# A change to a kernel

A Trainium2 kernel in raw Bass. Each change is traced through the code before it is run; then its result is given, and at the end why.

## The inputs

From the reference program:

~~~python
kernel_name = 'mk_dlrm_tower_d1_rec_r8_8e6c21'
~~~

The reference program's inputs, by name, type and shape:

~~~text
r_dense_features: float32 [2048, 128]
ids: int32 [2048, 26]
tbl_0: float32 [12500, 128]
tbl_1: float32 [1250, 128]
tbl_2: float32 [12500, 128]
tbl_3: float32 [125000, 128]
tbl_4: float32 [12500, 128]
tbl_5: float32 [12500, 128]
tbl_6: float32 [1000, 128]
tbl_7: float32 [1250, 128]
tbl_8: float32 [1250, 128]
tbl_9: float32 [1000, 128]
tbl_10: float32 [1250, 128]
tbl_11: float32 [12500, 128]
tbl_12: float32 [1250, 128]
tbl_13: float32 [12500, 128]
tbl_14: float32 [12500, 128]
tbl_15: float32 [1000, 128]
tbl_16: float32 [1000, 128]
tbl_17: float32 [1000, 128]
tbl_18: float32 [1000, 128]
tbl_19: float32 [12500, 128]
tbl_20: float32 [1000, 128]
tbl_21: float32 [1250, 128]
tbl_22: float32 [1000, 128]
tbl_23: float32 [1250, 128]
tbl_24: float32 [1250, 128]
tbl_25: float32 [1000, 128]
W_top1: float32 [607, 512]
b_top1: float32 [512]
W_top2: float32 [512, 256]
b_top2: float32 [256]
W_top3: float32 [256, 1]
~~~

## The kernel

This version passes the check below. Parts that the changes do not touch are left out, as marked.

~~~python
from contextlib import ExitStack
import concourse.bass as bass
from concourse import mybir
F32 = mybir.dt.float32
F32R = mybir.dt.float32r
I32 = mybir.dt.int32
ALU = mybir.AluOpType
ACT = mybir.ActivationFunctionType
P = 128
LOOKED_UP = (6, 9, 15, 16, 17, 18, 20, 22, 25)
GATHERED = tuple(f for f in range(26) if f not in LOOKED_UP)
FEATURES = 1 + len(GATHERED) + len(LOOKED_UP)
ROWS = 1 + len(GATHERED)
LOOKUPS = len(LOOKED_UP)
PAIRS = FEATURES * (FEATURES - 1) // 2
LATER = FEATURES - 1
BANK = 512
TILES = 4
CHUNK = TILES * P
GROUP = 4
GROUPS = P // GROUP
TALL = GROUP * FEATURES
QUAD = 32
ACROSS = (GROUP - 1) * QUAD + QUAD - 4
TURN = BANK // P
TURNS = -(-ROWS // TURN)
UNIT = 8
UNITS = GROUPS // UNIT
COLS_TURNS = -(-LATER // TURN)
K_PAIRS = 3
PK = PAIRS // K_PAIRS
K1 = 1 + K_PAIRS
K_ROWS = 8
HOTS = LOOKUPS * K_ROWS
H1_SLOTS = 2
HOT_SLOTS = 4
ID_SLOTS = 2
RING_ROWS = 44
RING_TILES = 3
BLOCKS = {
    **{("unit", t, u): 4 for t in range(1, TILES) for u in range(UNITS)},
# ... lines 42 to 44 left out
FIRST_HOTS = ("unit", 0, 2)
LATE = 6
assert sum(BLOCKS.values()) == HOTS and sum(n for step, n in BLOCKS.items() if step[0] == "unit") == LATE * K_ROWS
STEPS = ([("unit", t, u) for t in range(TILES) for u in range(UNITS)] + [("columns", g) for g in range(COLS_TURNS)]
         + [("pairs", k) for k in range(K_PAIRS)] + [("layer1", n) for n in range(4)])
LAYER2_AFTER = ((), (0,), (), (1, 2))
DMA = 16
SPREAD = 112
def offset(row):
    return row * FEATURES - row * (row + 1) // 2
def turn_range(g):
    return g * TURN, min((g + 1) * TURN, ROWS)
def turns_before(u, awaited):
    if awaited and u >= UNITS - 1:
        return range(TURNS - 1, TURNS - 1 + (u == UNITS))
    return range(-(-u * TURNS // UNITS), min(-(-(u + 1) * TURNS // UNITS), TURNS))
def turns_until(row):
    return row // ROWS * TURNS + row % ROWS // TURN + 1
def blocks_before(step):
    return sum(BLOCKS.get(before, 0) for before in STEPS[:STEPS.index(step)])
def blocks_after(*step):
    return range(blocks_before(step), blocks_before(step) + BLOCKS.get(step, 0))
def hots_after(*step):
    ahead = [min(n + HOT_SLOTS, HOTS) for n in (blocks_before(step), blocks_before(step) + BLOCKS.get(step, 0))]
    if STEPS.index(step) <= STEPS.index(FIRST_HOTS):
        return range(ahead[1] if step == FIRST_HOTS else 0)
    return range(ahead[0], ahead[1])
def dlrm_tower(nc, dense, ids, ids_t, tables, w1, b1, w2, b2, w3, out):
    B, D = dense.shape
    H1, H2 = w1.shape[1], w2.shape[1]
    N1, N2 = H1 // P, H2 // P
    chunks = B // CHUNK
    RK = tables[LOOKED_UP[0]].shape[0] // K_ROWS
    assert D == P and PK * K_PAIRS == PAIRS and B % CHUNK == 0
    assert all(tables[f].shape[0] == RK * K_ROWS for f in LOOKED_UP) and K_ROWS % HOT_SLOTS == 0
    first_pair, dense_again = D, D + PAIRS
    ALL_TURNS, ALL_UNITS = TILES * TURNS, TILES * UNITS
    COLS_STEPS = (-(-COLS_TURNS // 2), COLS_TURNS // 2)
    with ExitStack() as ctx:
        def sb(name, shape, dt=F32):
            return ctx.enter_context(nc.sbuf_tensor(name, shape, dt))
        def sem(name):
            return ctx.enter_context(nc.semaphore(name))
        ident = sb("ident", [P, P])
        w1_hi = sb("w1_hi", [P, K1, H1], F32R)
        w1_lo = sb("w1_lo", [P, K1, H1], F32R)
        w2_hi = sb("w2_hi", [P, N1, H2], F32R)
        w2_lo = sb("w2_lo", [P, N1, H2], F32R)
# ... lines 93 to 95 left out
        table_hi = sb("table_hi", [RK, LOOKUPS, K_ROWS, D], F32R)
        table_lo = sb("table_lo", [RK, LOOKUPS, K_ROWS, D], F32R)
        row_number_int = sb("row_number_int", [RK, K_ROWS], I32)
        index = sb("index", [P, chunks * TILES, 26], I32)
        rows = sb("rows", [P, RING_ROWS, D])
        turned = sb("turned", [P, 2, GROUPS, TALL])
        table_ids = sb("table_ids", [P, ID_SLOTS, CHUNK], I32)
        one_hot = sb("one_hot", [RK, HOT_SLOTS, CHUNK], F32R)
        looked_up = sb("looked_up", [P, LOOKUPS, CHUNK])
        input_hi = sb("input_hi", [P, K1, CHUNK], F32R)
        input_lo = sb("input_lo", [P, K1, CHUNK], F32R)
        gram = sb("gram", [P, TILES * GROUPS, LATER])
        h1_hi = sb("h1_hi", [P, H1_SLOTS, CHUNK], F32R)
        h1_lo = sb("h1_lo", [P, H1_SLOTS, CHUNK], F32R)
        pairs = turned[:, (TILES - 1) % 2].rearrange("p i f -> p (i f)")[:, 0:GROUP * PAIRS].rearrange("p (q f) -> p q f", q=GROUP)
        late_room = gram[:].rearrange("p a f -> p (a f)")
        h2 = late_room[:, 0:N2 * CHUNK].rearrange("p (n b) -> p n b", n=N2)
        y = late_room[0:1, N2 * CHUNK:(N2 + 1) * CHUNK]
        y_unit = N2 * CHUNK // (UNIT * LATER)
        raw = [room[0:RK, n * K_ROWS * D:(n + 1) * K_ROWS * D]
               for room in (looked_up[:, 0:LOOKUPS - 2].rearrange("p s b -> p (s b)"), turned[:].rearrange("p a i f -> p (a i f)"))
               for n in range(room.shape[1] // (K_ROWS * D))][0:LOOKUPS]
        w1_raw = gram[:].rearrange("p a f -> p (a f)")[:, 0:(K1 + 1) * H1].rearrange("p (k n) -> p k n", k=K1 + 1)
        w2_raw = looked_up[:, LOOKUPS - 2:LOOKUPS].rearrange("p s b -> p (s b)")
        assert N1 * H2 == 2 * CHUNK
        turn_bank = [ctx.enter_context(nc.psum_tensor(f"turn_bank{i}", [P, TURN, P], F32)) for i in range(2)]
        gram_bank = [ctx.enter_context(nc.psum_tensor(f"gram_bank{i}", [P, BANK], F32)) for i in range(2)]
        spare_bank = ctx.enter_context(nc.psum_tensor("spare_bank", [P, BANK], F32))
        row_number = ctx.enter_context(nc.psum_tensor("row_number", [P, BANK], F32))
        late_bank = [ctx.enter_context(nc.psum_tensor(f"late_bank{i}", [P, BANK], F32)) for i in range(2)]
        ident_made = sem("ident_made")
        numbers_made = sem("numbers_made")
        numbers_ready = sem("numbers_ready")
        weights_loaded = sem("weights_loaded")
# ... lines 130 to 133 left out
        w1_merged = sem("w1_merged")
        w1_hi_made = sem("w1_hi_made")
        w1_lo_made = sem("w1_lo_made")
        w2_hi_made = sem("w2_hi_made")
        w2_lo_made = sem("w2_lo_made")
        index_loaded = [sem(f"index_loaded{i}") for i in range(2)]
        dense_loaded = [sem(f"dense_loaded{i}") for i in range(RING_TILES)]
        ids_loaded = [sem(f"ids_loaded{s}") for s in range(LOOKUPS)]
        gathered = [[sem(f"gathered{i}_{g}") for g in range(TURNS)] for i in range(RING_TILES)]
        one_hot_made = sem("one_hot_made")
        one_hot_used = sem("one_hot_used")
        found_copied = sem("found_copied")
        found_placed = sem("found_placed")
        rows_turned = sem("rows_turned")
        rows_copied = sem("rows_copied")
        gram_done = sem("gram_done")
        gaps_cleared = sem("gaps_cleared")
        gram_copied = [sem(f"gram_copied{i}") for i in range(2)]
        cols_turned = sem("cols_turned")
        cols_copied = [sem(f"cols_copied{i}") for i in range(2)]
# ... lines 154 to 157 left out
        dense_split = sem("dense_split")
# ... lines 159 to 169 left out
        weight_loads = [
            (w1_raw[:, 0, :], w1[0:D, :]),
            (w1_raw[0:PK, 1:K1, :], w1_rows),
            (w1_raw[:, K1, :], w1[dense_again:dense_again + D, :]),
            (w2_raw.rearrange("p (k n) -> p k n", k=N1), w2.rearrange("(k p) n -> p k n", p=P)),
            (w3_sb[:], w3),
            (b1_sb[:], b1),
            (b2_sb[:], b2),
        ]
        index_tiles = ids.rearrange("(n p) f -> p n f", p=P)
        dense_tiles = dense.rearrange("(n p) d -> n p d", p=P)
        free_bank = [bank[:] for bank in (*gram_bank, spare_bank)]
# ... lines 182 to 188 left out
        def copy_products(engine, c, n):
            mine = int(engine is nc.scalar)
            copy = nc.scalar.copy if mine else nc.vector.tensor_copy
            if n // 2 == y_unit // 2:
                engine.wait_ge(stored, (c + 1) * DMA)
            engine.wait_ge(gram_done, c * ALL_UNITS + n + 1)
            of = gram_bank[mine][0:ACROSS, 0:UNIT * LATER].rearrange("p (k f) -> p k f", k=UNIT)
            copy(gram[0:ACROSS, n * UNIT:(n + 1) * UNIT, :], of).then_inc(gram_copied[mine], 1)
        def copy_cols(engine, c, g):
            copy = nc.scalar.copy if g % 2 else nc.vector.tensor_copy
            if g < 2:
                engine.wait_ge(dense_split, (c + 2) * TILES)
            engine.wait_ge(cols_turned, c * COLS_TURNS + g + 1)
            for i in range(g * TURN, min((g + 1) * TURN, LATER)):
                of = cols_bank[g][:, i % TURN * P:(i % TURN + 1) * P].rearrange("p (q f) -> p q f", q=GROUP)
                last = copy(pairs[:, :, offset(i):offset(i + 1)], of[:, :, i + 1:FEATURES])
            last.then_inc(cols_copied[g % 2], 1)
        def found_bank(s):
            return late_bank[s % 2][:] if s < LATE else whole_turn_bank[(s + 1) % 2]
        def height(k):
            return P if k == 0 else PK
        block = ctx.enter_context(nc.Block())
        @block.sync
        def _(sp):
            def load_dense(c, t):
                n = c * TILES + t
                if n * ROWS >= RING_ROWS:
                    sp.wait_ge(rows_turned, turns_until(n * ROWS - RING_ROWS))
                sp.dma_start(rows[:, n * ROWS % RING_ROWS, :], dense_tiles[n]).then_inc(dense_loaded[n % RING_TILES], DMA)
            def load_ids(c, s):
                lookup = c * LOOKUPS + s
                if lookup >= ID_SLOTS:
                    sp.wait_ge(one_hot_made, (lookup - ID_SLOTS + 1) * K_ROWS)
                sp.dma_start(table_ids[:, lookup % ID_SLOTS, :],
                             ids_t[LOOKED_UP[s], c * CHUNK:(c + 1) * CHUNK].partition_broadcast(P)).then_inc(ids_loaded[s], DMA)
            def load_table(s):
                of = tables[LOOKED_UP[s]].rearrange("(p k) d -> p (k d)", k=K_ROWS)
                sp.dma_start(raw[s][0:SPREAD], of[0:SPREAD]).then_inc(table_loaded[s], DMA)
                sp.dma_start(raw[s][SPREAD:RK], of[SPREAD:RK]).then_inc(table_rest_loaded[s], DMA)
            def store(c):
                sp.wait_ge(y_copied, c + 2)
                sp.dma_start(out[c * CHUNK:(c + 1) * CHUNK, :].rearrange("b n -> n b"), y).then_inc(stored, DMA)
            sp.dma_start(index[:, 0:1, :], index_tiles[:, 0:1, :]).then_inc(index_loaded[0], DMA)
            load_ids(0, 0)
            load_table(0)
            load_dense(0, 0)
            sp.dma_start(index[:, 1:, :], index_tiles[:, 1:, :]).then_inc(index_loaded[1], DMA)
            load_table(1)
            load_ids(0, 1)
            for s in range(2, LOOKUPS):
                load_table(s)
            load_dense(0, 1)
            load_ids(0, ID_SLOTS)
            for to, of in weight_loads:
                sp.dma_start(to, of).then_inc(weights_loaded, DMA)
            load_dense(0, 2)
            for s in range(ID_SLOTS + 1, LOOKUPS):
                load_ids(0, s)
            load_dense(0, 3)
            for c in range(1, chunks):
                for s in range(ID_SLOTS):
# ... lines 250 to 257 left out
            store(chunks - 1)
            sp.wait_ge(stored, (chunks + 1) * DMA)
        @block.gpsimd
        def _(pool):
            pool.memset(ident[:], 0.0).then_inc(ident_made, 1)
            pool.iota(row_number_int[:], pattern=[[1, K_ROWS]], base=0, channel_multiplier=K_ROWS).then_inc(numbers_made, 1)
            pool.wait_ge(ident_made, 1)
            pool.affine_select(out=ident[:], in_=ident[:], compare_op=ALU.not_equal, fill=1.0, base=0,
                               pattern=[[-1, P]], channel_multiplier=1).then_inc(ident_made, 1)
            for t in range(chunks * TILES):
                if t < 2:
                    pool.wait_ge(index_loaded[t], DMA)
                for n, f in enumerate(GATHERED):
                    row = t * ROWS + n + 1
                    if row >= RING_ROWS and (n == 0 or (row - RING_ROWS) % ROWS % TURN == 0):
                        pool.wait_ge(rows_turned, turns_until(row - RING_ROWS))
                    pool.indirect_dma_start(
                        out=rows[:, row % RING_ROWS, :], out_offset=None, in_=tables[f],
                        in_offset=bass.IndirectOffsetOnAxis(ap=index[:, t, f:f + 1], axis=0),
                    ).then_inc(gathered[t % RING_TILES][(n + 1) // TURN], DMA)
        @block.tensor
        def _(pe):
            def look_up(c, blocks):
                for n in blocks:
                    s, k = divmod(n, K_ROWS)
                    if k == 0 and s >= LATE:
                        pe.wait_ge(rows_copied, (c + 1) * ALL_TURNS)
                    if k == 0 and s >= 2:
                        pe.wait_ge(found_copied, (c + 1) * LOOKUPS + s - 1)
                    pe.wait_ge(one_hot_made, c * HOTS + n + 1)
                    hot = one_hot[:, n % HOT_SLOTS, :]
                    bank = found_bank(s)
                    pe.matmul(bank, table_hi[:, s, k, :], hot, start=k == 0, stop=False)
                    pe.matmul(bank, table_lo[:, s, k, :], hot, start=False, stop=k == K_ROWS - 1).then_inc(one_hot_used, 1)
            def turn_rows(c, t, turns):
                tile = c * TILES + t
                i, times = tile % RING_TILES, tile // RING_TILES + 1
                for g in turns:
                    n = t * TURNS + g
                    f0, f1 = turn_range(g)
                    if g == 0:
                        pe.wait_ge(dense_loaded[i], times * DMA)
                        pe.wait_ge(found_copied, (c + 2) * LOOKUPS)
                    pe.wait_ge(gathered[i][g], times * DMA * (f1 - f0 - (g == 0)))
                    pe.wait_ge(rows_copied, (c + 1) * ALL_TURNS + n - 1)
                    for f in range(f0, f1):
                        last = pe.transpose(turn_bank[n % 2][:, f - f0, :], rows[:, (tile * ROWS + f) % RING_ROWS, :], ident[:])
                    last.then_inc(rows_turned, 1)
            def products(c, t, u):
                if u == 0:
                    pe.wait_ge(rows_copied, (c + 1) * ALL_TURNS + (t + 1) * TURNS)
                    pe.wait_ge(found_placed, (c + 1) * TILES + t + 1)
                n = t * UNITS + u
                pe.wait_ge(gram_copied[n % 2], (c + 1) * (ALL_UNITS // 2) + n // 2)
                for k in range(UNIT):
                    for q in range(GROUP):
                        sample = turned[:, t % 2, u * UNIT + k, q * FEATURES:(q + 1) * FEATURES]
                        last = pe.matmul(gram_bank[n % 2][q * QUAD:q * QUAD + FEATURES, k * LATER:(k + 1) * LATER],
                                         sample, sample[:, 0:LATER], start=True, stop=True)
                last.then_inc(gram_done, 1)
            def turn_products(c, g):
                if g == 0:
# ... lines 320 to 366 left out
            def layer3(c):
                for k in range(N2):
                    pe.wait_ge(h2_made, (c + 1) * N2 + k + 1)
                    last = pe.matmul(y_bank, w3_sb[:, k:k + 1], h2[:, k, :], start=k == 0, stop=k == N2 - 1)
                last.then_inc(y_summed, 1)
            def work_off(c, more):
                for t in range(TILES):
                    awaited = not more and t == TILES - 2
                    for u in range(UNITS):
                        if t + 1 < TILES:
                            turn_rows(c, t + 1, turns_before(u, awaited))
                        products(c, t, u)
                        if more:
                            if blocks_before(("unit", t, u)) == 0:
                                pe.wait_ge(y_copied, c + 1)
                            look_up(c + 1, blocks_after("unit", t, u))
                    if awaited:
                        turn_rows(c, t + 1, turns_before(UNITS, awaited))
                dense_ahead(c, 0, more)
                for g in range(COLS_TURNS):
                    turn_products(c, g)
                    if more:
                        if g == COLS_TURNS - 1:
                            pe.wait_ge(cols_copied[1], c * COLS_STEPS[1] + 1)
                        look_up(c + 1, blocks_after("columns", g))
                for k in range(K_PAIRS):
                    turn_pairs(c, k)
                    if more:
                        look_up(c + 1, blocks_after("pairs", k))
                dense_ahead(c, 1, more)
                for n in range(N1):
                    layer1(c, n)
                    if more:
                        look_up(c + 1, blocks_after("layer1", n))
                    for k in LAYER2_AFTER[n]:
                        layer2(c, k)
                if more:
                    turn_rows(c + 1, 0, range(0, 2))
                layer2(c, N1 - 1)
                if more:
                    turn_rows(c + 1, 0, range(2, TURNS))
                layer3(c)
            for s in range(LOOKUPS):
                pe.wait_ge(lo_made, s + 1)
                look_up(0, range(s * K_ROWS, (s + 1) * K_ROWS))
            pe.wait_ge(ident_made, 2)
            pe.wait_ge(gaps_cleared, 2)
            turn_rows(0, 0, range(TURNS))
            pe.wait_ge(weights_loaded, len(weight_loads) * DMA)
            pe.wait_ge(w1_lo_made, K1)
            pe.wait_ge(w2_lo_made, 1)
            for c in range(chunks - 1):
                work_off(c, True)
            work_off(chunks - 1, False)
        @block.scalar
        def _(act):
            def copy_found(c, blocks):
                for n in blocks:
                    s = n // K_ROWS
                    if n == K_ROWS - 1:
                        act.wait_ge(found_placed, (c + 1) * TILES)
                    if n % K_ROWS == K_ROWS - 1:
                        act.wait_ge(one_hot_used, (c + 1) * HOTS + n + 1)
                        bank = found_bank(s)
                        nc.scalar.copy(looked_up[:, s, :], bank).then_inc(found_copied, 1)
            def place_found(c, t):
                act.wait_ge(found_copied, (c + 2) * LOOKUPS)
                if t >= 2:
                    act.wait_ge(gram_done, c * ALL_UNITS + (t - 1) * UNITS)
                to = turned[:, t % 2].rearrange("p i (q f) -> p f q i", q=GROUP)[:, ROWS:FEATURES]
                of = looked_up[:, :, t * P:(t + 1) * P].rearrange("p s (q i) -> p s q i", q=GROUP)
                nc.scalar.copy(to, of).then_inc(found_placed, 1)
            def copy_rows(c, t, turns):
                for g in turns:
                    n = t * TURNS + g
                    if g == 0:
                        act.wait_ge(dense_split, (c + 1) * TILES + t - 1)
                    act.wait_ge(rows_turned, c * ALL_TURNS + n + 1)
                    f0, f1 = turn_range(g)
                    to = turned[:, t % 2].rearrange("p i (q f) -> p f q i", q=GROUP)
                    of = turn_bank[n % 2][:, 0:f1 - f0, :].rearrange("p f (q i) -> p f q i", q=GROUP)
                    nc.scalar.copy(to[:, f0:f1], of).then_inc(rows_copied, 1)
            def copy_pairs(c, k):
                act.wait_ge(pairs_turned, c * K_PAIRS + k + 1)
                nc.scalar.copy(input_hi[0:PK, 1 + k, :], pairs_bank[k][0:PK, :]).then_inc(pairs_hi_made, 1)
            def relu1(c, n):
                if n >= H1_SLOTS:
                    act.wait_ge(h1_used, c * (N1 - 1) + n - H1_SLOTS + 1)
                act.wait_ge(h1_summed, c * N1 + n + 1)
                for to, made in ((h1_hi[:, n % H1_SLOTS, :], h1_hi_made), (h1_bank[n], h1_made)):
                    nc.scalar.activation(to, h1_bank[n], ACT.Relu, bias=b1_sb[:, n:n + 1]).then_inc(made, 1)
            def relu2(c, n):
                act.wait_ge(h2_summed, c * N2 + n + 1)
                nc.scalar.activation(h2[:, n, :], h2_bank[n], ACT.Relu,
                                     bias=b2_sb[:, n:n + 1]).then_inc(h2_made, 1)
            def copy_output(c):
                act.wait_ge(y_summed, c + 1)
                nc.scalar.copy(y, y_bank).then_inc(y_copied, 1)
            def work_off(c, more):
                for t in range(TILES):
                    awaited = not more and t == TILES - 2
                    for u in range(UNITS):
                        if u == 0 and t == TILES - 2:
                            place_found(c, TILES - 1)
                            if more:
                                copy_found(c + 1, range(blocks_before(("unit", t, 0))))
                        if t + 1 < TILES:
                            copy_rows(c, t + 1, turns_before(u, awaited))
                        if u % 2:
                            copy_products(act, c, t * UNITS + u)
                        if u == 1 and t < TILES - 2:
                            place_found(c, t + 1)
                        if more and t >= TILES - 2:
                            copy_found(c + 1, blocks_after("unit", t, u))
                    if awaited:
                        copy_rows(c, t + 1, turns_before(UNITS, awaited))
                for g in range(COLS_TURNS):
                    if g % 2:
                        copy_cols(act, c, g)
                    if more:
                        copy_found(c + 1, blocks_after("columns", g))
                for k in range(K_PAIRS):
                    copy_pairs(c, k)
                    if more:
                        copy_found(c + 1, blocks_after("pairs", k))
                for n in range(N1):
                    relu1(c, n)
                    if more:
                        copy_found(c + 1, blocks_after("layer1", n))
                if more:
                    copy_rows(c + 1, 0, range(0, 2))
                    place_found(c + 1, 0)
                for n in range(N2):
                    relu2(c, n)
                if more:
                    copy_rows(c + 1, 0, range(2, TURNS))
                copy_output(c)
            act.sem_inc(rows_copied, ALL_TURNS)
            act.sem_inc(found_copied, LOOKUPS)
            act.sem_inc(found_placed, TILES)
            act.sem_inc(gram_copied[1], ALL_UNITS // 2)
            act.sem_inc(h2_made, N2)
            act.sem_inc(y_copied, 1)
            act.sem_inc(stored, DMA)
            for s in range(LOOKUPS):
                act.wait_ge(table_loaded[s], DMA)
                act.wait_ge(table_rest_loaded[s], DMA)
                nc.scalar.copy(table_hi[:, s].rearrange("p k d -> p (k d)"), raw[s]).then_inc(hi_made, 1)
            for s in range(LOOKUPS):
                if s == LOOKUPS - 2:
                    act.wait_ge(w2_lo_made, 1)
                copy_found(0, range(s * K_ROWS, (s + 1) * K_ROWS))
                if s == LOOKUPS - 3:
                    act.wait_ge(w1_merged, 1)
                    nc.scalar.copy(w2_hi[:].rearrange("p k n -> p (k n)"), w2_raw).then_inc(w2_hi_made, 1)
                    for k in range(K1):
                        nc.scalar.copy(w1_hi[0:height(k), k], w1_raw[0:height(k), k]).then_inc(w1_hi_made, 1)
            act.wait_ge(lo_made, LOOKUPS)
            act.wait_ge(w1_lo_made, K1)
            copy_rows(0, 0, range(TURNS))
            place_found(0, 0)
            for c in range(chunks - 1):
                work_off(c, True)
            work_off(chunks - 1, False)
        @block.vector
        def _(dve):
            def one_hots(c, blocks):
                for n in blocks:
                    s, k = divmod(n, K_ROWS)
                    if k == 0:
                        dve.wait_ge(ids_loaded[s], (c + 1) * DMA)
                    dve.wait_ge(one_hot_used, (c + 1) * HOTS + n - HOT_SLOTS + 1)
                    nc.vector.tensor_tensor(one_hot[:, n % HOT_SLOTS, :], table_ids[0:RK, (c * LOOKUPS + s) % ID_SLOTS, :],
                                            row_number[0:RK, k:k + 1].broadcast_to([RK, CHUNK]), ALU.is_equal).then_inc(one_hot_made, 1)
            def copy(to, of):
                return nc.vector.tensor_tensor(to, of, of, ALU.max)
            def split_dense(c, t):
                samples = slice(t * P, (t + 1) * P)
                dense_t = turned[:, t % 2].rearrange("p i (q f) -> p f q i", q=GROUP)[:, 0]
                hi, lo = (part[:, 0, samples].rearrange("p (q i) -> p q i", q=GROUP) for part in (input_hi, input_lo))
                copy(hi, dense_t).then_inc(dense_hi_made, 1)
                dve.wait_ge(dense_hi_made, c * TILES + t + 1)
                nc.vector.tensor_tensor(lo, dense_t, hi.bitcast(F32), ALU.subtract).then_inc(dense_split, 1)
            def split_pairs(c, k):
                dve.wait_ge(pairs_hi_made, c * K_PAIRS + k + 1)
                nc.vector.tensor_tensor(input_lo[0:PK, 1 + k, :], pairs_bank[k][0:PK, :],
                                        input_hi[0:PK, 1 + k, :].bitcast(F32), ALU.subtract).then_inc(pairs_split, 1)
            def split_h1(c, n):
                dve.wait_ge(h1_hi_made, c * N1 + n + 1)
                dve.wait_ge(h1_made, c * N1 + n + 1)
                nc.vector.tensor_tensor(h1_lo[:, n % H1_SLOTS, :], h1_bank[n],
                                        h1_hi[:, n % H1_SLOTS, :].bitcast(F32), ALU.subtract).then_inc(h1_split, 1)
            def work_off(c, more):
                for t in range(TILES):
                    for u in range(UNITS):
                        if u % 2 == 0:
                            copy_products(dve, c, t * UNITS + u)
                        if u + 1 == UNITS:
                            split_dense(c, t)
                        if more:
                            one_hots(c + 1, hots_after("unit", t, u))
                for g in range(COLS_TURNS):
                    if g % 2 == 0:
                        copy_cols(dve, c, g)
                    if more:
                        one_hots(c + 1, hots_after("columns", g))
                for k in range(K_PAIRS):
                    split_pairs(c, k)
                    if more:
                        one_hots(c + 1, hots_after("pairs", k))
                for n in range(N1):
                    if more:
                        one_hots(c + 1, hots_after("layer1", n))
                    split_h1(c, n)
            dve.sem_inc(gram_copied[0], ALL_UNITS // 2)
            dve.sem_inc(one_hot_used, HOTS)
            dve.sem_inc(dense_split, TILES)
            dve.wait_ge(numbers_made, 1)
            nc.vector.tensor_copy(row_number[0:RK, 0:K_ROWS], row_number_int[:]).then_inc(numbers_ready, 1)
            for i in range(2):
                nc.vector.memset(gram_bank[i][:, 0:UNIT * LATER], 0.0).then_inc(gaps_cleared, 1)
            dve.wait_ge(numbers_ready, 1)
            one_hots(0, range(HOT_SLOTS))
            for s in range(LOOKUPS):
                dve.wait_ge(hi_made, s + 1)
                nc.vector.tensor_tensor(table_lo[:, s].rearrange("p k d -> p (k d)"), raw[s],
                                        table_hi[:, s].rearrange("p k d -> p (k d)").bitcast(F32), ALU.subtract).then_inc(lo_made, 1)
                one_hots(0, range(max(HOT_SLOTS, s * K_ROWS), (s + 1) * K_ROWS))
                if s == LOOKUPS - 3:
                    dve.wait_ge(weights_loaded, len(weight_loads) * DMA)
                    nc.vector.tensor_tensor(w1_raw[:, 0], w1_raw[:, 0], w1_raw[:, K1], ALU.add).then_inc(w1_merged, 1)
                if s == LOOKUPS - 1:
                    dve.wait_ge(w2_hi_made, 1)
                    nc.vector.tensor_tensor(w2_lo[:].rearrange("p k n -> p (k n)"), w2_raw,
                                            w2_hi[:].rearrange("p k n -> p (k n)").bitcast(F32), ALU.subtract).then_inc(w2_lo_made, 1)
                    for k in range(K1):
                        dve.wait_ge(w1_hi_made, k + 1)
                        nc.vector.tensor_tensor(w1_lo[0:height(k), k], w1_raw[0:height(k), k],
                                                w1_hi[0:height(k), k].bitcast(F32), ALU.subtract).then_inc(w1_lo_made, 1)
            dve.wait_ge(w1_lo_made, K1)
            dve.wait_ge(lo_made, LOOKUPS)
            for c in range(chunks - 1):
                work_off(c, True)
            work_off(chunks - 1, False)
_TABLES = [f"tbl_{i}" for i in range(26)]
_INS = ["r_dense_features", "ids", *_TABLES, "W_top1", "b_top1", "W_top2", "b_top2", "W_top3"]
_BY_PARTITION = ("b_top1", "b_top2", "W_top3")
# ... lines 614 to 621 left out
def kernel(**inputs):
# ... lines 623 to 633 left out
    for name, a in given.items():
        a = _np.ascontiguousarray(a)
        arrays[f"in_{name}_dram"] = a
        args[name] = nc.dram_tensor(f"in_{name}_dram", a.shape, _mybir.dt.from_np(a.dtype), kind="ExternalInput").ap()
    shape = (given["r_dense_features"].shape[0], 1)
    out = nc.dram_tensor("out_0_dram", shape, F32, kind="ExternalOutput").ap()
# ... lines 640 to 644 left out
~~~

## The check

Each version is built for the chip and then run in the instruction-level simulator with its race detector on. The run must end, and the outputs must be finite and agree with the reference within bounds. A version can fail by a data race, a semaphore race, a deadlock, NaN or inf, wrong values, a read of memory that it has not written, or a refusal by the build. The simulator fills memory that was never written with NaN and refuses most reads of bytes that still belong to an earlier tile.

## Change 1, to the kernel above

~~~diff
--- before.py
+++ after.py
@@ -35,6 +35,8 @@
 H1_SLOTS = 2
 HOT_SLOTS = 4
 ID_SLOTS = 2
+ID_BANKS = 3
+FIRST_TILES = (0, 1, TILES)
 RING_ROWS = 44
 RING_TILES = 3
 BLOCKS = {
@@ -96,6 +98,7 @@
         table_hi = sb("table_hi", [RK, LOOKUPS, K_ROWS, D], F32R)
         table_lo = sb("table_lo", [RK, LOOKUPS, K_ROWS, D], F32R)
         row_number_int = sb("row_number_int", [RK, K_ROWS], I32)
+        row_number_sb = sb("row_number_sb", [RK, K_ROWS])
         index = sb("index", [P, chunks * TILES, 26], I32)
         rows = sb("rows", [P, RING_ROWS, D])
         turned = sb("turned", [P, 2, GROUPS, TALL])
@@ -108,16 +111,18 @@
         h1_hi = sb("h1_hi", [P, H1_SLOTS, CHUNK], F32R)
         h1_lo = sb("h1_lo", [P, H1_SLOTS, CHUNK], F32R)
         pairs = turned[:, (TILES - 1) % 2].rearrange("p i f -> p (i f)")[:, 0:GROUP * PAIRS].rearrange("p (q f) -> p q f", q=GROUP)
+        raw = [room[0:RK, n * K_ROWS * D:(n + 1) * K_ROWS * D]
+               for room in (looked_up[:, 0:LOOKUPS - 2].rearrange("p s b -> p (s b)"), turned[:].rearrange("p a i f -> p (a i f)"))
+               for n in range(room.shape[1] // (K_ROWS * D))][0:LOOKUPS]
         late_room = gram[:].rearrange("p a f -> p (a f)")
         h2 = late_room[:, 0:N2 * CHUNK].rearrange("p (n b) -> p n b", n=N2)
         y = late_room[0:1, N2 * CHUNK:(N2 + 1) * CHUNK]
         y_unit = N2 * CHUNK // (UNIT * LATER)
-        raw = [room[0:RK, n * K_ROWS * D:(n + 1) * K_ROWS * D]
-               for room in (looked_up[:, 0:LOOKUPS - 2].rearrange("p s b -> p (s b)"), turned[:].rearrange("p a i f -> p (a i f)"))
-               for n in range(room.shape[1] // (K_ROWS * D))][0:LOOKUPS]
-        w1_raw = gram[:].rearrange("p a f -> p (a f)")[:, 0:(K1 + 1) * H1].rearrange("p (k n) -> p k n", k=K1 + 1)
-        w2_raw = looked_up[:, LOOKUPS - 2:LOOKUPS].rearrange("p s b -> p (s b)")
-        assert N1 * H2 == 2 * CHUNK
+        w1_raw = late_room[:, 0:K1 * H1].rearrange("p (k n) -> p k n", k=K1)
+        w2_raw = late_room[:, K1 * H1:K1 * H1 + N1 * H2]
+        w1_again = looked_up[:, LOOKUPS - 3, :]
+        id_rows = table_ids[0:26, 0, :]
+        id_values = table_ids[0:26, 1, :].bitcast(F32)
         turn_bank = [ctx.enter_context(nc.psum_tensor(f"turn_bank{i}", [P, TURN, P], F32)) for i in range(2)]
         gram_bank = [ctx.enter_context(nc.psum_tensor(f"gram_bank{i}", [P, BANK], F32)) for i in range(2)]
         spare_bank = ctx.enter_context(nc.psum_tensor("spare_bank", [P, BANK], F32))
@@ -136,18 +141,22 @@
         w1_lo_made = sem("w1_lo_made")
         w2_hi_made = sem("w2_hi_made")
         w2_lo_made = sem("w2_lo_made")
-        index_loaded = [sem(f"index_loaded{i}") for i in range(2)]
+        index_loaded = [sem(f"index_loaded{i}") for i in range(len(FIRST_TILES))]
+        id_rows_loaded = sem("id_rows_loaded")
+        id_values_made = sem("id_values_made")
+        ids_spread = sem("ids_spread")
+        ids_copied = sem("ids_copied")
         dense_loaded = [sem(f"dense_loaded{i}") for i in range(RING_TILES)]
         ids_loaded = [sem(f"ids_loaded{s}") for s in range(LOOKUPS)]
         gathered = [[sem(f"gathered{i}_{g}") for g in range(TURNS)] for i in range(RING_TILES)]
         one_hot_made = sem("one_hot_made")
         one_hot_used = sem("one_hot_used")
         found_copied = sem("found_copied")
+        first_placed = sem("first_placed")
         found_placed = sem("found_placed")
         rows_turned = sem("rows_turned")
-        rows_copied = sem("rows_copied")
+        rows_copied = [sem(f"rows_copied{i}") for i in range(2)]
         gram_done = sem("gram_done")
-        gaps_cleared = sem("gaps_cleared")
         gram_copied = [sem(f"gram_copied{i}") for i in range(2)]
         cols_turned = sem("cols_turned")
         cols_copied = [sem(f"cols_copied{i}") for i in range(2)]
@@ -170,7 +179,7 @@
         weight_loads = [
             (w1_raw[:, 0, :], w1[0:D, :]),
             (w1_raw[0:PK, 1:K1, :], w1_rows),
-            (w1_raw[:, K1, :], w1[dense_again:dense_again + D, :]),
+            (w1_again, w1[dense_again:dense_again + D, :]),
             (w2_raw.rearrange("p (k n) -> p k n", k=N1), w2.rearrange("(k p) n -> p k n", p=P)),
             (w3_sb[:], w3),
             (b1_sb[:], b1),
@@ -203,6 +212,32 @@
                 of = cols_bank[g][:, i % TURN * P:(i % TURN + 1) * P].rearrange("p (q f) -> p q f", q=GROUP)
                 last = copy(pairs[:, :, offset(i):offset(i + 1)], of[:, :, i + 1:FEATURES])
             last.then_inc(cols_copied[g % 2], 1)
+        def copy_rows(engine, c, t, turns):
+            copy = nc.scalar.copy if engine is nc.scalar else nc.vector.tensor_copy
+            for g in turns:
+                n = t * TURNS + g
+                engine.wait_ge(dense_split, (c + 1) * TILES + t - 1)
+                engine.wait_ge(rows_turned, c * ALL_TURNS + n + 1)
+                f0, f1 = turn_range(g)
+                to = turned[:, t % 2].rearrange("p i (q f) -> p f q i", q=GROUP)
+                of = turn_bank[n % 2][:, 0:f1 - f0, :].rearrange("p f (q i) -> p f q i", q=GROUP)
+                copy(to[:, f0:f1], of).then_inc(rows_copied[n % 2], 1)
+        def place_found(engine, c, t):
+            copy, placed = (nc.scalar.copy, found_placed) if engine is nc.scalar else (nc.vector.tensor_copy, first_placed)
+            engine.wait_ge(found_copied, (c + 2) * LOOKUPS)
+            if t >= 2:
+                engine.wait_ge(gram_done, c * ALL_UNITS + (t - 1) * UNITS)
+            to = turned[:, t % 2].rearrange("p i (q f) -> p f q i", q=GROUP)[:, ROWS:FEATURES]
+            of = looked_up[:, :, t * P:(t + 1) * P].rearrange("p s (q i) -> p s q i", q=GROUP)
+            copy(to, of).then_inc(placed, 1)
+        def wait_all_rows(engine, turns):
+            for i in range(2):
+                if (turns + 1 - i) // 2 > 0:
+                    engine.wait_ge(rows_copied[i], (turns + 1 - i) // 2)
+        def id_bank(s):
+            return free_bank[s % ID_BANKS][0:RK, :]
+        def id_slot(s):
+            return looked_up[0:RK, LOOKUPS - 2 + (s + 1) % 2, :]
         def found_bank(s):
             return late_bank[s % 2][:] if s < LATE else whole_turn_bank[(s + 1) % 2]
         def height(k):
@@ -217,8 +252,7 @@
                 sp.dma_start(rows[:, n * ROWS % RING_ROWS, :], dense_tiles[n]).then_inc(dense_loaded[n % RING_TILES], DMA)
             def load_ids(c, s):
                 lookup = c * LOOKUPS + s
-                if lookup >= ID_SLOTS:
-                    sp.wait_ge(one_hot_made, (lookup - ID_SLOTS + 1) * K_ROWS)
+                sp.wait_ge(one_hot_made, max(lookup - ID_SLOTS + 1, LOOKUPS) * K_ROWS)
                 sp.dma_start(table_ids[:, lookup % ID_SLOTS, :],
                              ids_t[LOOKED_UP[s], c * CHUNK:(c + 1) * CHUNK].partition_broadcast(P)).then_inc(ids_loaded[s], DMA)
             def load_table(s):
@@ -228,22 +262,22 @@
             def store(c):
                 sp.wait_ge(y_copied, c + 2)
                 sp.dma_start(out[c * CHUNK:(c + 1) * CHUNK, :].rearrange("b n -> n b"), y).then_inc(stored, DMA)
-            sp.dma_start(index[:, 0:1, :], index_tiles[:, 0:1, :]).then_inc(index_loaded[0], DMA)
-            load_ids(0, 0)
+            def load_index(i):
+                first, end = [*FIRST_TILES, chunks * TILES][i:i + 2]
+                sp.dma_start(index[:, first:end, :], index_tiles[:, first:end, :]).then_inc(index_loaded[i], DMA)
+            load_index(0)
+            sp.dma_start(id_rows, ids_t[:, 0:CHUNK]).then_inc(id_rows_loaded, DMA)
             load_table(0)
             load_dense(0, 0)
-            sp.dma_start(index[:, 1:, :], index_tiles[:, 1:, :]).then_inc(index_loaded[1], DMA)
-            load_table(1)
-            load_ids(0, 1)
-            for s in range(2, LOOKUPS):
+            load_index(1)
+            for s in range(1, LOOKUPS):
                 load_table(s)
-            load_dense(0, 1)
-            load_ids(0, ID_SLOTS)
+                if s == 4:
+                    load_dense(0, 1)
             for to, of in weight_loads:
                 sp.dma_start(to, of).then_inc(weights_loaded, DMA)
+            load_index(2)
             load_dense(0, 2)
-            for s in range(ID_SLOTS + 1, LOOKUPS):
-                load_ids(0, s)
             load_dense(0, 3)
             for c in range(1, chunks):
                 for s in range(ID_SLOTS):
@@ -265,8 +299,8 @@
             pool.affine_select(out=ident[:], in_=ident[:], compare_op=ALU.not_equal, fill=1.0, base=0,
                                pattern=[[-1, P]], channel_multiplier=1).then_inc(ident_made, 1)
             for t in range(chunks * TILES):
-                if t < 2:
-                    pool.wait_ge(index_loaded[t], DMA)
+                if t in FIRST_TILES:
+                    pool.wait_ge(index_loaded[FIRST_TILES.index(t)], DMA)
                 for n, f in enumerate(GATHERED):
                     row = t * ROWS + n + 1
                     if row >= RING_ROWS and (n == 0 or (row - RING_ROWS) % ROWS % TURN == 0):
@@ -281,7 +315,7 @@
                 for n in blocks:
                     s, k = divmod(n, K_ROWS)
                     if k == 0 and s >= LATE:
-                        pe.wait_ge(rows_copied, (c + 1) * ALL_TURNS)
+                        wait_all_rows(pe, c * ALL_TURNS)
                     if k == 0 and s >= 2:
                         pe.wait_ge(found_copied, (c + 1) * LOOKUPS + s - 1)
                     pe.wait_ge(one_hot_made, c * HOTS + n + 1)
@@ -299,14 +333,18 @@
                         pe.wait_ge(dense_loaded[i], times * DMA)
                         pe.wait_ge(found_copied, (c + 2) * LOOKUPS)
                     pe.wait_ge(gathered[i][g], times * DMA * (f1 - f0 - (g == 0)))
-                    pe.wait_ge(rows_copied, (c + 1) * ALL_TURNS + n - 1)
+                    if c * ALL_TURNS + n >= 2:
+                        pe.wait_ge(rows_copied[n % 2], (c * ALL_TURNS + n) // 2)
                     for f in range(f0, f1):
                         last = pe.transpose(turn_bank[n % 2][:, f - f0, :], rows[:, (tile * ROWS + f) % RING_ROWS, :], ident[:])
                     last.then_inc(rows_turned, 1)
             def products(c, t, u):
                 if u == 0:
-                    pe.wait_ge(rows_copied, (c + 1) * ALL_TURNS + (t + 1) * TURNS)
-                    pe.wait_ge(found_placed, (c + 1) * TILES + t + 1)
+                    wait_all_rows(pe, c * ALL_TURNS + (t + 1) * TURNS)
+                    if t == 0:
+                        pe.wait_ge(first_placed, c + 1)
+                    else:
+                        pe.wait_ge(found_placed, c * (TILES - 1) + t)
                 n = t * UNITS + u
                 pe.wait_ge(gram_copied[n % 2], (c + 1) * (ALL_UNITS // 2) + n // 2)
                 for k in range(UNIT):
@@ -406,11 +444,23 @@
                 if more:
                     turn_rows(c + 1, 0, range(2, TURNS))
                 layer3(c)
+            def spread_ids(s):
+                if s == 0:
+                    pe.wait_ge(ident_made, 2)
+                    pe.wait_ge(id_values_made, 1)
+                if s >= ID_BANKS:
+                    pe.wait_ge(ids_copied, s - ID_BANKS + 1)
+                f = LOOKED_UP[s]
+                pe.matmul(id_bank(s), ident[0:26, f:f + 1].broadcast_to([26, RK]), id_values,
+                          start=True, stop=True).then_inc(ids_spread, 1)
+            for s in range(ID_BANKS):
+                spread_ids(s)
             for s in range(LOOKUPS):
                 pe.wait_ge(lo_made, s + 1)
                 look_up(0, range(s * K_ROWS, (s + 1) * K_ROWS))
-            pe.wait_ge(ident_made, 2)
-            pe.wait_ge(gaps_cleared, 2)
+                if s + ID_BANKS < LOOKUPS:
+                    spread_ids(s + ID_BANKS)
+            pe.wait_ge(ids_copied, LOOKUPS)
             turn_rows(0, 0, range(TURNS))
             pe.wait_ge(weights_loaded, len(weight_loads) * DMA)
             pe.wait_ge(w1_lo_made, K1)
@@ -423,29 +473,13 @@
             def copy_found(c, blocks):
                 for n in blocks:
                     s = n // K_ROWS
-                    if n == K_ROWS - 1:
-                        act.wait_ge(found_placed, (c + 1) * TILES)
+                    if n == K_ROWS - 1 and c > 0:
+                        act.wait_ge(first_placed, c)
+                        act.wait_ge(found_placed, c * (TILES - 1))
                     if n % K_ROWS == K_ROWS - 1:
                         act.wait_ge(one_hot_used, (c + 1) * HOTS + n + 1)
                         bank = found_bank(s)
                         nc.scalar.copy(looked_up[:, s, :], bank).then_inc(found_copied, 1)
-            def place_found(c, t):
-                act.wait_ge(found_copied, (c + 2) * LOOKUPS)
-                if t >= 2:
-                    act.wait_ge(gram_done, c * ALL_UNITS + (t - 1) * UNITS)
-                to = turned[:, t % 2].rearrange("p i (q f) -> p f q i", q=GROUP)[:, ROWS:FEATURES]
-                of = looked_up[:, :, t * P:(t + 1) * P].rearrange("p s (q i) -> p s q i", q=GROUP)
-                nc.scalar.copy(to, of).then_inc(found_placed, 1)
-            def copy_rows(c, t, turns):
-                for g in turns:
-                    n = t * TURNS + g
-                    if g == 0:
-                        act.wait_ge(dense_split, (c + 1) * TILES + t - 1)
-                    act.wait_ge(rows_turned, c * ALL_TURNS + n + 1)
-                    f0, f1 = turn_range(g)
-                    to = turned[:, t % 2].rearrange("p i (q f) -> p f q i", q=GROUP)
-                    of = turn_bank[n % 2][:, 0:f1 - f0, :].rearrange("p f (q i) -> p f q i", q=GROUP)
-                    nc.scalar.copy(to[:, f0:f1], of).then_inc(rows_copied, 1)
             def copy_pairs(c, k):
                 act.wait_ge(pairs_turned, c * K_PAIRS + k + 1)
                 nc.scalar.copy(input_hi[0:PK, 1 + k, :], pairs_bank[k][0:PK, :]).then_inc(pairs_hi_made, 1)
@@ -467,19 +501,19 @@
                     awaited = not more and t == TILES - 2
                     for u in range(UNITS):
                         if u == 0 and t == TILES - 2:
-                            place_found(c, TILES - 1)
+                            place_found(act, c, TILES - 1)
                             if more:
                                 copy_found(c + 1, range(blocks_before(("unit", t, 0))))
                         if t + 1 < TILES:
-                            copy_rows(c, t + 1, turns_before(u, awaited))
+                            copy_rows(act, c, t + 1, turns_before(u, awaited))
                         if u % 2:
                             copy_products(act, c, t * UNITS + u)
                         if u == 1 and t < TILES - 2:
-                            place_found(c, t + 1)
+                            place_found(act, c, t + 1)
                         if more and t >= TILES - 2:
                             copy_found(c + 1, blocks_after("unit", t, u))
                     if awaited:
-                        copy_rows(c, t + 1, turns_before(UNITS, awaited))
+                        copy_rows(act, c, t + 1, turns_before(UNITS, awaited))
                 for g in range(COLS_TURNS):
                     if g % 2:
                         copy_cols(act, c, g)
@@ -494,37 +528,46 @@
                     if more:
                         copy_found(c + 1, blocks_after("layer1", n))
                 if more:
-                    copy_rows(c + 1, 0, range(0, 2))
-                    place_found(c + 1, 0)
+                    copy_rows(act, c + 1, 0, (0,))
                 for n in range(N2):
                     relu2(c, n)
                 if more:
-                    copy_rows(c + 1, 0, range(2, TURNS))
+                    copy_rows(act, c + 1, 0, (2, 4))
                 copy_output(c)
-            act.sem_inc(rows_copied, ALL_TURNS)
             act.sem_inc(found_copied, LOOKUPS)
-            act.sem_inc(found_placed, TILES)
             act.sem_inc(gram_copied[1], ALL_UNITS // 2)
             act.sem_inc(h2_made, N2)
             act.sem_inc(y_copied, 1)
             act.sem_inc(stored, DMA)
-            for s in range(LOOKUPS):
+            def round_table(s):
                 act.wait_ge(table_loaded[s], DMA)
                 act.wait_ge(table_rest_loaded[s], DMA)
                 nc.scalar.copy(table_hi[:, s].rearrange("p k d -> p (k d)"), raw[s]).then_inc(hi_made, 1)
-            for s in range(LOOKUPS):
-                if s == LOOKUPS - 2:
-                    act.wait_ge(w2_lo_made, 1)
-                copy_found(0, range(s * K_ROWS, (s + 1) * K_ROWS))
-                if s == LOOKUPS - 3:
-                    act.wait_ge(w1_merged, 1)
-                    nc.scalar.copy(w2_hi[:].rearrange("p k n -> p (k n)"), w2_raw).then_inc(w2_hi_made, 1)
-                    for k in range(K1):
-                        nc.scalar.copy(w1_hi[0:height(k), k], w1_raw[0:height(k), k]).then_inc(w1_hi_made, 1)
+            def copy_ids(s):
+                if s >= 2:
+                    act.wait_ge(one_hot_made, (s - 1) * K_ROWS)
+                act.wait_ge(ids_spread, s + 1)
+                nc.scalar.copy(id_slot(s), id_bank(s)).then_inc(ids_copied, 1)
+            round_table(0)
+            copy_ids(0)
+            round_table(1)
+            copy_ids(1)
+            round_table(2)
+            round_table(3)
+            for s in range(2, LOOKUPS):
+                copy_ids(s)
+                copy_found(0, range((s - 2) * K_ROWS, (s - 1) * K_ROWS))
+                if s + 2 < LOOKUPS:
+                    round_table(s + 2)
+            act.wait_ge(w1_merged, 1)
+            nc.scalar.copy(w2_hi[:].rearrange("p k n -> p (k n)"), w2_raw).then_inc(w2_hi_made, 1)
+            for k in range(K1):
+                nc.scalar.copy(w1_hi[0:height(k), k], w1_raw[0:height(k), k]).then_inc(w1_hi_made, 1)
+            copy_found(0, range((LOOKUPS - 2) * K_ROWS, HOTS))
             act.wait_ge(lo_made, LOOKUPS)
+            copy_rows(act, 0, 0, (0, 2, 4))
+            act.wait_ge(w2_lo_made, 1)
             act.wait_ge(w1_lo_made, K1)
-            copy_rows(0, 0, range(TURNS))
-            place_found(0, 0)
             for c in range(chunks - 1):
                 work_off(c, True)
             work_off(chunks - 1, False)
@@ -534,10 +577,18 @@
                 for n in blocks:
                     s, k = divmod(n, K_ROWS)
                     if k == 0:
-                        dve.wait_ge(ids_loaded[s], (c + 1) * DMA)
+                        if c == 0:
+                            dve.wait_ge(ids_copied, s + 1)
+                        else:
+                            dve.wait_ge(ids_loaded[s], c * DMA)
                     dve.wait_ge(one_hot_used, (c + 1) * HOTS + n - HOT_SLOTS + 1)
-                    nc.vector.tensor_tensor(one_hot[:, n % HOT_SLOTS, :], table_ids[0:RK, (c * LOOKUPS + s) % ID_SLOTS, :],
-                                            row_number[0:RK, k:k + 1].broadcast_to([RK, CHUNK]), ALU.is_equal).then_inc(one_hot_made, 1)
+                    hot = one_hot[:, n % HOT_SLOTS, :]
+                    if c == 0:
+                        last = nc.vector.tensor_scalar(hot, id_slot(s), row_number_sb[:, k:k + 1], None, ALU.is_equal)
+                    else:
+                        last = nc.vector.tensor_tensor(hot, table_ids[0:RK, (c * LOOKUPS + s) % ID_SLOTS, :],
+                                                       row_number[0:RK, k:k + 1].broadcast_to([RK, CHUNK]), ALU.is_equal)
+                    last.then_inc(one_hot_made, 1)
             def copy(to, of):
                 return nc.vector.tensor_tensor(to, of, of, ALU.max)
             def split_dense(c, t):
@@ -578,33 +629,38 @@
                     if more:
                         one_hots(c + 1, hots_after("layer1", n))
                     split_h1(c, n)
+                if more:
+                    place_found(dve, c + 1, 0)
+                    copy_rows(dve, c + 1, 0, (1, 3))
             dve.sem_inc(gram_copied[0], ALL_UNITS // 2)
             dve.sem_inc(one_hot_used, HOTS)
             dve.sem_inc(dense_split, TILES)
+            dve.wait_ge(id_rows_loaded, DMA)
+            nc.vector.tensor_copy(id_values, id_rows).then_inc(id_values_made, 1)
             dve.wait_ge(numbers_made, 1)
             nc.vector.tensor_copy(row_number[0:RK, 0:K_ROWS], row_number_int[:]).then_inc(numbers_ready, 1)
-            for i in range(2):
-                nc.vector.memset(gram_bank[i][:, 0:UNIT * LATER], 0.0).then_inc(gaps_cleared, 1)
-            dve.wait_ge(numbers_ready, 1)
+            nc.vector.tensor_copy(row_number_sb[:], row_number_int[:]).then_inc(numbers_ready, 1)
+            dve.wait_ge(numbers_ready, 2)
             one_hots(0, range(HOT_SLOTS))
             for s in range(LOOKUPS):
                 dve.wait_ge(hi_made, s + 1)
                 nc.vector.tensor_tensor(table_lo[:, s].rearrange("p k d -> p (k d)"), raw[s],
                                         table_hi[:, s].rearrange("p k d -> p (k d)").bitcast(F32), ALU.subtract).then_inc(lo_made, 1)
                 one_hots(0, range(max(HOT_SLOTS, s * K_ROWS), (s + 1) * K_ROWS))
-                if s == LOOKUPS - 3:
+                if s == LOOKUPS - 2:
                     dve.wait_ge(weights_loaded, len(weight_loads) * DMA)
-                    nc.vector.tensor_tensor(w1_raw[:, 0], w1_raw[:, 0], w1_raw[:, K1], ALU.add).then_inc(w1_merged, 1)
-                if s == LOOKUPS - 1:
-                    dve.wait_ge(w2_hi_made, 1)
-                    nc.vector.tensor_tensor(w2_lo[:].rearrange("p k n -> p (k n)"), w2_raw,
-                                            w2_hi[:].rearrange("p k n -> p (k n)").bitcast(F32), ALU.subtract).then_inc(w2_lo_made, 1)
-                    for k in range(K1):
-                        dve.wait_ge(w1_hi_made, k + 1)
-                        nc.vector.tensor_tensor(w1_lo[0:height(k), k], w1_raw[0:height(k), k],
-                                                w1_hi[0:height(k), k].bitcast(F32), ALU.subtract).then_inc(w1_lo_made, 1)
+                    nc.vector.tensor_tensor(w1_raw[:, 0], w1_raw[:, 0], w1_again, ALU.add).then_inc(w1_merged, 1)
+            dve.wait_ge(w2_hi_made, 1)
+            nc.vector.tensor_tensor(w2_lo[:].rearrange("p k n -> p (k n)"), w2_raw,
+                                    w2_hi[:].rearrange("p k n -> p (k n)").bitcast(F32), ALU.subtract).then_inc(w2_lo_made, 1)
+            for k in range(K1):
+                dve.wait_ge(w1_hi_made, k + 1)
+                nc.vector.tensor_tensor(w1_lo[0:height(k), k], w1_raw[0:height(k), k],
+                                        w1_hi[0:height(k), k].bitcast(F32), ALU.subtract).then_inc(w1_lo_made, 1)
             dve.wait_ge(w1_lo_made, K1)
             dve.wait_ge(lo_made, LOOKUPS)
+            place_found(dve, 0, 0)
+            copy_rows(dve, 0, 0, (1, 3))
             for c in range(chunks - 1):
                 work_off(c, True)
             work_off(chunks - 1, False)
~~~

### Trace

1. The hunks in order.
- Constants: `ID_BANKS = 3`, `FIRST_TILES = (0, 1, 4)`.
- SBUF: `row_number_sb` is new. `w1_raw` now has K1 slices in `gram`, `w2_raw` follows it, `w1_again = looked_up[:, LOOKUPS - 3, :]`, and `id_rows`/`id_values` lie in `table_ids` slots 0 and 1.
- Semaphores: `index_loaded` x3, `id_rows_loaded`, `id_values_made`, `ids_spread`, `ids_copied`, `first_placed` and `rows_copied` x2 come in; `gaps_cleared` goes.
- `weight_loads`: the second dense block goes to `w1_again`.
- Helpers `copy_rows`, `place_found`, `wait_all_rows`, `id_bank`, `id_slot`.
- Sync: new load order; `load_ids` only for c >= 1. Gpsimd: three index waits.
- Tensor: `spread_ids`, parity waits on `rows_copied`, wait on `ids_copied`.
- Scalar: prologue interleaves `round_table`, `copy_ids`, `copy_found`; chunk turns 0, 2, 4 stay here.
- Vector: `tensor_scalar` one-hots for chunk 0, merge at `s == LOOKUPS - 2`, memsets gone, turns 1, 3 and the first `place_found` come here.

2. Sizes. FEATURES = 27, ROWS = 18, LOOKUPS = 9, TURNS = 5, K_PAIRS = 3, K1 = 4. The layer-1 steps give N1 = 4 and H1 = 512. The former `assert N1 * H2 == 2 * CHUNK` gives 1024 floats for W2. `w1_raw` takes 2048 and `w2_raw` ends at 3072, inside 128*26 = 3328. `raw[0..2]` cover `looked_up` slots 0 to 5 (3 x 1024 floats), and `raw[3..8]` lie in `turned`. Slot 6 holds `w1_again`; slots 7 and 8 hold the ids.

3. Is the gap in the gram banks still written once the memsets are gone? `copy_products` reads partitions 0:124 and columns 0:208, while the products write only 27 of each 32 partitions. `spread_ids(0)` and `spread_ids(1)` write both gram banks over 0:RK and 512 columns. RK's value is not worked out here; SPREAD = 112 only says that it should exceed 112. RK >= 124 covers every gap with finite values. This stays a small unknown.

4. Is the id matmul legal and in order? The operands are fp32 SBUF with K = 26 starting at partition 0 and the output is one PSUM bank of 512 fp32, which fits the one-bank limit. `ident_made` 2 and `id_values_made` 1 come before it. `spread_ids(3)` waits `ids_copied` 1, so bank 0 has been read. Each scalar read waits `ids_spread`. A one-column selector from `ident` picks row f, so each partition gets feature f's ids.

5. Id slots: s = 0 uses slot 8, s = 1 slot 7, s = 2 slot 8. `copy_ids(2)` waits `one_hot_made` 8, which ends the reads of slot 8 for s = 0. At s = 8, `copy_ids` waits 56, which ends the reads for s = 6. Vector waits `ids_copied` s + 1 before reading. The final results for lookups 7 and 8 overwrite slots 7 and 8 only after `one_hot_used` for those lookups, hence after their one-hots were read.

6. Prologue deadlock? `copy_ids(2)` needs one-hots 0..7. Those need `hi_made` 1 and use by `look_up(0)`, which needs `lo_made` 1. `look_up(0, lookup 2)` needs one found copy, which scalar makes in its s = 2 trip. `copy_ids(4)` needs 24 one-hots and `hi_made` 3, and four tables are rounded before the loop. At s = 8, 56 one-hots need `hi_made` 7 (`round_table(6)` came at s = 4). No cycle appears.

7. `rows_copied` by parity: turn 5 on the tensor engine waits `rows_copied[1]` >= 2, meeting vector's turns 1 and 3. Scalar's turn 5 waits `rows_turned` 6, so its increment follows vector's. Across chunks, turn 21 waits 10, which all odd turns 1..19 supply. The two writers of one semaphore are ordered through the tensor engine.

8. `found_placed` now counts three per chunk and `first_placed` one. `products(c, 0, 0)` waits `first_placed` c + 1, and t = 3 waits 3c + 3. Before lookup 0 of chunk c, scalar waits c and 3c. The counts agree.

9. Who touches slot 6 of `looked_up` in the prologue? There are three parties:
- the DMA `(w1_again, w1[dense_again:dense_again + D, :])`, issued by sync with no wait before it except the printed queue order;
- vector's read, `nc.vector.tensor_tensor(w1_raw[:, 0], w1_raw[:, 0], w1_again, ALU.add).then_inc(w1_merged, 1)`;
- scalar's `nc.scalar.copy(looked_up[:, s, :], bank)` for lookup 6.

10. In which trip does scalar write lookup 6? The loop `for s in range(2, LOOKUPS)` runs `copy_found(0, range((s - 2) * K_ROWS, (s - 1) * K_ROWS))`. Trip 2 writes slot 0, trip 5 writes slot 3, and trip 8 takes blocks 48..55, which is slot 6. `act.wait_ge(w1_merged, 1)` stands after the loop, so it does not guard that write. Only lookups 7 and 8 come after it.

11. Does another wait order it? For block 55 the write waits `one_hot_used` 72 + 56, from the tensor engine's lookup 6, which needs `lo_made` 7, `one_hot_made` 56 and found copies of lookup 4. `copy_ids(8)` waits `one_hot_made` 56 and `ids_spread` 9; `spread_ids(8)` follows lookup 5. Vector reaches the merge only in its s = 7 trip, after one-hots 56..63 and `weights_loaded`. So the waits reach no further than vector's s = 6 trip, and none of them involves `weights_loaded`. Neither the merge's read nor the DMA into slot 6 is ordered with scalar's copy. The bytes coincide: partitions 0:128, 512 floats.

12. Can the slots 0 to 5 have the same problem with raw tables? Lookup 5 writes slot 5 (`raw[2]`) after `lo_made` 6, so that reuse is closed.

13. `gram` as weight room: scalar waits `w2_lo_made` and `w1_lo_made` K1 before the chunks, and vector waits the latter after its own reads. `table_ids` is refilled only at `one_hot_made` >= 72, long after `id_values` served all spreads. The hidden lines of `turn_products`, `layer1` and others are left out and not needed here.

14. Weighing: the unordered accesses of `looked_up` slot 6 exist on every schedule, since no semaphore connects them. RK against 124 is only an unknown. If scalar came first, values could also be wrong, but a detector would report the conflict at the access itself. The forecast is a data race between scalar's copy of lookup 6 and the load or merge of `w1_again`.

Verdict before the run: it fails with a data race (chance of passing: 5 in 100).

### Result

The version failed with a data race.

~~~text
RaceCondition: Single-core race (core 0)
WRITE(looked_up) without proper synchronization with prior op WRITE(looked_up) that updates weights_loaded to 48, but this WRITE only waited on weights_loaded >= 0. The prior op is SDMA packets on HWDGE queue of SP (qSPDynamicHW) engines 0,1,2,3,4,5,6,7,8,9,10,11,12,13,14,15 (#25 on engine 0).
Prior Instruction I-77 :  SP DMACopy out=[dt.float32@looked_up_set+3072:[[4608, 128], [1, 512]]] in=[dt.float32@in_W_top1_dram_set+245248:[[512, 128], [1, 512]]] queue=qSPDynamicHW mode=Copy oob_is_err=True cce_op=AluOpType.bypass single_packet=False ant_dge_precooked=True  update:S[weights_loaded]+=16
Current Instruction I-5281 : ACT TensorCopy wait:S[one_hot_used]>=128 out=[dt.float32@looked_up_set+3072:[[4608, 128], [1, 512]]] in=[dt.float32@turn_bank1_set:[[512, 128], [1, 512]]]  update:S[found_copied]++1
~~~

## Trying a fix

Steps 9 to 11 found this fault. I-77 is the `w1_again` load: offset 3072 is 6 * 512, slot 6. I-5281 waits `one_hot_used` 128 = 72 + 56 and copies lookup 6 there. A repair must put `w1_merged` before that copy; moving the wait into trip 8 does so.

~~~diff
--- before.py
+++ after.py
@@ -557,8 +557,9 @@
             for s in range(2, LOOKUPS):
                 copy_ids(s)
+                if s == LOOKUPS - 1:
+                    act.wait_ge(w1_merged, 1)
                 copy_found(0, range((s - 2) * K_ROWS, (s - 1) * K_ROWS))
                 if s + 2 < LOOKUPS:
                     round_table(s + 2)
-            act.wait_ge(w1_merged, 1)
             nc.scalar.copy(w2_hi[:].rearrange("p k n -> p (k n)"), w2_raw).then_inc(w2_hi_made, 1)
             for k in range(K1):
~~~

The merge follows `weights_loaded` 112 and reads slot 6, so waiting for `w1_merged` orders the copy after load and read. The new risk is a deadlock: the merge needs one-hots 56 to 63, thus `one_hot_used` 72 + 60. Lookup 7 needs `found_copied` 15, `ids_copied` 8 and `lo_made` 8, all available by scalar's trip 7. No cycle appears. RK against 124 and left-out lines could still hide a second fault. Chance of passing: 84 in 100.

The patched version passed the check.

The pass confirms that `w1_merged` closes the conflict over slot 6 without a deadlock. The patch cures the fault: the copy now follows both the load and its reader. It gives up the overlap of lookup 6's copy with the weight loads and the merge. Lookup 8's matmuls came after both already, because vector makes one-hot 64 in its s = 8 trip, after the merge. The try says that a repair must put `w1_merged` before the copy; that is one repair, and loading `w1_again` into bytes that nothing else touches in the meantime would be another. The pass does not show the value of RK, and the patched version was not run on a chip.

## Why change 1 failed

The rule is that an engine's write needs synchronization with a prior access of the same bytes by another engine or a DMA. The Trainium skill's architecture page calls unsynchronized concurrent access to the same memory a real hazard. Before the change the second block lay in `gram`, and the weights in slots 7 and 8 were covered by `act.wait_ge(w2_lo_made, 1)` before lookup 7's copy.

On a chip (not run) a late DMA would destroy lookup 6's rows, and an early copy would spoil the merged weights.

The trace in hindsight. The forecast was right, and by the true cause. Steps 9 to 11 decided it: slot 6, trip 8, and a wait chain that ends at vector's s = 6 trip. Step 9's count of three parties is one short: `place_found(dve, 0, 0)` also reads slot 6 before the chunks. It waits `found_copied` 18, so it follows scalar's copy and does not change the verdict.

Step 3 left RK open. The patched version keeps the memsets removed and passed, so the simulator accepts the gaps. The pass also fits the closures of steps 4 to 8 and 12, since the repair touches only the place of one wait. Step 13 names left-out lines without resting on them.

To carry over. When a load is moved into a buffer that later results overwrite, find the loop trip in which the overwrite of that slot happens, and check that some wait, direct or through a chain, orders the load and all its readers before that trip's write. A wait that stands after the loop cannot do so.
